# A change to a kernel

A Trainium2 kernel in raw Bass for eight cores. Each change is traced through the code before it is run; then its result is given, and at the end why.

## The inputs

From the reference program:

~~~python
kernel_name = 'mk_sandwich_d1_jaxref_2048_8c7254'
def setup_inputs(seed: int = 0):
    np.random.seed(seed)
    _w = jnp.asarray
    def _L0_attn_setup():
        import jax, jax.numpy as jnp
        import numpy as np
        HIDDEN = 2048
        HEADS = 16
        HEAD_DIM = HIDDEN // HEADS
        NEG = -10000000000.0
        key = jax.random.key(seed)
        k1, k2, k3 = jax.random.split(key, 3)
        x = jax.random.normal(k1, (2, 2048, HIDDEN), dtype=jnp.float32)
        w_qkv = jax.random.normal(k2, (HIDDEN, 3 * HIDDEN), dtype=jnp.float32) / np.sqrt(HIDDEN)
        w_out = jax.random.normal(k3, (HIDDEN, HIDDEN), dtype=jnp.float32) / np.sqrt(HIDDEN)
        return {'x': x, 'w_qkv': w_qkv, 'w_out': w_out}
    _L0_attn_in = _L0_attn_setup()
    def _L0_ffn_setup():
        import jax, jax.numpy as jnp
        import numpy as np
        NUM_EXPERTS = 8
        RANK = 16
        TOP_K = 2
        SCALING = 32.0 / RANK
        IN_F = 2048
        OUT_F = 2048
        key = jax.random.key(seed)
        k1, k2, k3, k4, k5 = jax.random.split(key, 5)
        B, T = (4, 2048)
        x = jax.random.normal(k1, (B, T, IN_F), dtype=jnp.float32)
        bound_w = 1.0 / np.sqrt(IN_F)
        weight = jax.random.uniform(k2, (OUT_F, IN_F), jnp.float32, -bound_w, bound_w)
        lora_A = jax.random.uniform(k3, (NUM_EXPERTS, RANK, IN_F), jnp.float32, -bound_w, bound_w)
        lora_B = 0.02 * jax.random.normal(k4, (NUM_EXPERTS, OUT_F, RANK), dtype=jnp.float32)
        router_w = jax.random.uniform(k5, (NUM_EXPERTS, IN_F), jnp.float32, -bound_w, bound_w)
        return {'x': x, 'weight': weight, 'lora_A': lora_A, 'lora_B': lora_B, 'router_w': router_w}
    _L0_ffn_in = _L0_ffn_setup()
    _d = {
        "L0_attn_x": _L0_attn_in["x"],
        "L0_attn_w_qkv": _L0_attn_in["w_qkv"],
        "L0_attn_w_out": _L0_attn_in["w_out"],
        "L0_ffn_weight": _L0_ffn_in["weight"],
        "L0_ffn_lora_A": _L0_ffn_in["lora_A"],
        "L0_ffn_lora_B": _L0_ffn_in["lora_B"],
        "L0_ffn_router_w": _L0_ffn_in["router_w"],
    }
    _x0 = _d["L0_attn_x"]
    _d["L0_attn_x"] = jax.random.normal(jax.random.fold_in(jax.random.key(seed), 1), (8, 2048, 2048), dtype=_x0.dtype)
    del _x0
    return _d
~~~

## The kernel

This version passes the check below. Parts that the changes do not touch are left out, as marked.

~~~python
import numpy as np
import ml_dtypes
import concourse.bass as bass
import concourse.mybir as mybir
from concourse.bass_utils import run_bass_kernel_spmd
from contextlib import ExitStack
F32 = mybir.dt.float32
BF16 = mybir.dt.bfloat16
AF = mybir.ActivationFunctionType
ALU = mybir.AluOpType
AX = mybir.AxisListType
S = 2048
D = 2048
H = 16
DH = 128
NT = 16
NCH = 16
EXP_BIAS = -20.0
EPS = 1e-5
QSCALE = float(1.0 / np.sqrt(128.0))
UNITS = []
for _b in range(4):
# ... lines 23 to 27 left out
NU = len(UNITS)
AT = {u: i for i, u in enumerate(UNITS)}
# ... lines 30 to 32 left out
RING = 20
def unit_of_tile(x):
    i = 0
    while SC0[i + 1] <= x:
        i += 1
    return i
def score_bank(x):
    return (4, 5)[x % 2] if x >= SC0[NU - 1] else (4, 5, 2)[x % 3]
def score_bank_before(x):
    for y in range(x - 1, max(x - 6, -1), -1):
        if score_bank(y) == score_bank(x):
            return y + 1
    return 0
def av_bank(a):
    return 6 if a >= 4 * (NU - 1) - 1 or a % 2 == 0 else 3
STEPS_UNIT = 12
STEPS_LAST = 12
LN_STEPS = {4: (0, 0), 6: (0, 1), 8: (1, 0), 10: (1, 1)}
def steps(i):
    return STEPS_LAST if i == NU else STEPS_UNIT
def scores_at(i, k):
    if i < 1:
        return []
    n = SC0[i] - SC0[i - 1]
    return [j for j in range(n) if j * 10 // n == k]
def av_at(i, k):
    out = []
    if i >= 2 and k == 0:
        out.append((i - 2, 3))
    if 1 <= i and 9 <= k <= 11:
        out.append((i - 1, k - 9))
    return out
PE_TILES = 8
VW = 144
def build_program():
    nc = bass.Bass("TRN2", target_bir_lowering=False,
                   dynamic_dma_scratch_size=16384)
    x_in = nc.dram_tensor("x", [S, D], F32, kind="ExternalInput").ap()
    wqkv = nc.dram_tensor("wqkv", [H, D, 384], F32, kind="ExternalInput").ap()
    w_out = nc.dram_tensor("w_out", [D, D], F32, kind="ExternalInput").ap()
    weightT = nc.dram_tensor("weightT", [D, D], F32, kind="ExternalInput").ap()
    ra_in = nc.dram_tensor("ra", [D, 136], F32, kind="ExternalInput").ap()
    bflat_in = nc.dram_tensor("bflat", [128, D], F32, kind="ExternalInput").ap()
    out = nc.dram_tensor("out", [S, D], F32, kind="ExternalOutput").ap()
# ... lines 77 to 84 left out
    with ExitStack() as st:
        en = st.enter_context
        def sem(name):
            return nc.alloc_semaphore(name)
        R1 = en(nc.sbuf_tensor("R1", [128, 32768], BF16))
        R2 = en(nc.sbuf_tensor("R2", [128, 32768], BF16))
        R3 = en(nc.sbuf_tensor("R3", [128, 38912], BF16))
        cbuf = en(nc.sbuf_tensor("cbuf", [128, 544], mybir.dt.uint8))
        sst = en(nc.sbuf_tensor("sst", [128, 8 * 32], F32))
        srcp = en(nc.sbuf_tensor("srcp", [128, 4], F32))
        PS = en(nc.psum_tensor("PS", [128, 4096], F32))
# ... lines 96 to 98 left out
        EBIAS = scon[:, 0:1]
        EPSC = scon[:, 1:2]
        wbf = R3[:, 0:12288]
# ... lines 102 to 104 left out
        Vaug = R3[:, 18432:23040]
        expT = R3[:, 23040:33280]
        att = R3[:, 33280:34304]
        xln = R3[:, 34304:38400]
        wT = R3[:, 6144:38912]
        xr = [R3[:, 2048 * s:2048 * s + 2048].bitcast(F32) for s in range(3)]
        xstage = [R2[:, 16384 + 4096 * s:16384 + 4096 * s + 4096].bitcast(F32)
                  for s in range(4)]
# ... lines 113 to 121 left out
        snm = small[:, 32:34]
        x2s = R1[:, 16384:20480].bitcast(F32)
        ost = [R1[:, 20480:24576].bitcast(F32), R1[:, 24576:28672].bitcast(F32)]
        def bank(n, w=512):
            return PS[:, 512 * n:512 * n + w]
        def tbank(n):
            return PS[:, 512 * n:512 * n + 512].bitcast(BF16)
        def xt_bank(g):
            return 7 - g if g < 8 else 7
        def slot(x):
            return expT[:, 512 * (x % RING):512 * (x % RING) + 512]
        ld_const = sem("ld_const")
        ld_x = [sem("ld_x%d" % s) for s in range(4)]
        ld_w = [sem("ld_w0"), sem("ld_w1")]
        ld_wo = [sem("ld_wo%d" % q) for q in range(4)]
        ld_xr = [sem("ld_xr%d" % s) for s in range(3)]
        ld_wt = sem("ld_wt")
        ld_ra = sem("ld_ra")
        ld_b = sem("ld_b")
        st_out = [sem("st_out0"), sem("st_out1")]
        x_stats = sem("x_stats")
        x_aggr = sem("x_aggr")
        x_log = sem("x_log")
        x_rstd = sem("x_rstd")
        xn_done = sem("xn_done")
        xt_done = sem("xt_done")
        xt_copied = sem("xt_copied")
        xd_moved = [sem("xd_moved0"), sem("xd_moved1")]
        ones_set = sem("ones_set")
# ... lines 151 to 161 left out
        wo_dead = sem("wo_dead")
# ... lines 163 to 168 left out
        x2_done = sem("x2_done")
# ... lines 170 to 186 left out
        f_shift = sem("f_shift")
        rs_done = sem("rs_done")
        o_done = sem("o_done")
        last_sum = sem("last_sum")
        last_dve = sem("last_dve")
        last_act = sem("last_act")
        last_pool = sem("last_pool")
        def bn(s, f):
            return sst[:, 32 * s + 6 * f:32 * s + 6 * f + 6]
        def bns(s):
            return sst[:, 32 * s:32 * s + 24]
        def mv(s):
            return sst[:, 32 * s + 24:32 * s + 26]
        def mean(s):
            return sst[:, 32 * s + 24:32 * s + 25]
        def var(s):
            return sst[:, 32 * s + 25:32 * s + 26]
        def lnv(s):
            return sst[:, 32 * s + 26:32 * s + 27]
        def rstd(s):
            return sst[:, 32 * s + 27:32 * s + 28]
        def shift(s):
            return sst[:, 32 * s + 28:32 * s + 29]
        def pair(q):
            return (2, 4, 6)[q % 3]
        def moved(n):
            return 16 * (n // 2 + 1)
        def sp_program(e):
            def load_x(t):
                if t >= 4:
                    e.wait_ge(xn_done, t - 3)
                e.dma_start(out=xstage[t % 4],
                            in_=x_in[128 * t:128 * t + 128, :]
                            ).then_inc(ld_x[t % 4], 16)
            def turn_tokens(t):
                b, o = t // 4, 128 * (t % 4)
                e.wait_ge(xn_done, t + 1)
                e.dma_start(
                    out=R1[:, 8192 * b:8192 * b + 8192]
                    .rearrange("p (c f) -> p c f", f=512)[:, :, o:o + 128],
                    in_=xln[:, 2048 * (t % 2):2048 * (t % 2) + 2048],
                    transpose=True).then_inc(xd_moved[t % 2], 16)
            def turn_v(i):
                h, b = UNITS[i]
                e.wait_ge(qkv_copied, 3 * i + 3)
                if i == 0:
                    e.wait_ge(ones_set, 1)
                if h >= 2:
                    e.wait_ge(av_done, 4 * (AT[(h - 2, 3)] + 1))
                v = 16 * VW * (h % 2) + VW * 4 * b
                e.dma_start(
                    out=Vaug[:, v:v + 4 * VW]
                    .rearrange("p (k f) -> p k f", f=VW)[:, :, 0:128],
                    in_=VTs[:, 512 * (i % 2):512 * (i % 2) + 512],
                    transpose=True).then_inc(v_moved[i % 2], 16)
            def turn_att(i):
                h, b = UNITS[i]
                e.wait_ge(att_done, 4 * i + 4)
                if b >= 2:
                    e.wait_ge(xn_done, NT)
                e.dma_start(
                    out=R2[:].rearrange("p (t f) -> p t f", f=2048)
                    [:, 4 * b:4 * b + 4, 128 * h:128 * h + 128],
                    in_=att[:, 512 * (i % 2):512 * (i % 2) + 512],
                    transpose=True).then_inc(at_moved[i % 2], 16)
            def load_xr(q):
                if q >= 3:
                    e.wait_ge(x2_done, q - 2)
                e.dma_start(out=xr[q % 3],
                            in_=x_in[128 * (q // 2):128 * (q // 2) + 128,
                                     1024 * (q % 2):1024 * (q % 2) + 1024]
                            ).then_inc(ld_xr[q % 3], 16)
            def turn_x2(t):
                e.wait_ge(x2n_done, t + 1)
                if t < 2:
                    e.wait_ge(wo_dead, t + 1)
                else:
                    e.wait_ge(ff_done, 4 * (t - 2) + 4)
                e.dma_start(
                    out=x2T[t % 2].rearrange("p (c f) -> p c f", f=128),
                    in_=xln2[t % 2], transpose=True).then_inc(x2_moved[t % 2], 16)
            def store(t):
                e.wait_ge(o_done, 2 * t + 2)
                e.dma_start(out=out[128 * t:128 * t + 128, :], in_=ost[t % 2]
                            ).then_inc(st_out[t % 2], 16)
            e.dma_start(out=cbuf[:], in_=consts_t.ap()).then_inc(ld_const, 16)
            for t in range(9):
                load_x(t)
            for i in range(NU + 1):
                if i >= 1:
                    turn_v(i - 1)
                if i == NU:
                    e.wait_ge(qkv_done, 3 * (AT[(14, 3)] + 1))
                    for q in range(3):
                        load_xr(q)
                if i >= 2:
                    turn_att(i - 2)
                for t in (5 + 2 * i, 6 + 2 * i):
                    if t + 4 < NT:
                        load_x(t + 4)
                    if PE_TILES <= t < NT:
                        turn_tokens(t)
            turn_att(NU - 1)
            for q in range(3, 2 * NT):
                load_xr(q)
            turn_x2(0)
            turn_x2(1)
            for t in range(1, NT):
                if t + 1 < NT:
                    turn_x2(t + 1)
                store(t - 1)
            for f in (0, 2, 1, 3):
                if f < 2:
                    e.wait_ge(last_dve, f + 1)
                else:
                    e.wait_ge(last_pool, f - 1)
                e.dma_start(out=out[128 * (NT - 1):128 * NT, 512 * f:512 * f + 512],
                            in_=ost[1][:, 512 * f:512 * f + 512]
                            ).then_inc(st_out[1], 16)
            e.wait_ge(st_out[0], 16 * 8)
            e.wait_ge(st_out[1], 16 * 11)
        def pool_program(e):
            for h in range(H):
                p = h % 2
                if h >= 2:
                    e.wait_ge(qkv_done, 3 * (AT[(h - 2, 3)] + 1))
                e.dma_start(
                    out=wbf[:, 6144 * p:6144 * p + 6144]
                    .rearrange("p (x f) -> p x f", f=384),
                    in_=wqkv[h].rearrange("(x p) f -> p x f", p=128)
                ).then_inc(ld_w[p], 16)
            for q in range(4):
                e.wait_ge(qkv_done, 3 * (AT[(15, q)] + 1))
                for f in range(4):
                    e.dma_start(
                        out=R1[:, 8192 * q:8192 * q + 8192]
                        .rearrange("p (x f) -> p x f", f=2048)
                        [:, :, 512 * f:512 * f + 512],
                        in_=w_out[512 * q:512 * q + 512, 512 * f:512 * f + 512]
                        .rearrange("(x p) f -> p x f", p=128)
                    ).then_inc(ld_wo[q], 16)
            for hh in range(2):
                if hh == 0:
                    e.wait_ge(av_done, 4 * NU)
                else:
                    e.wait_ge(at_moved[0], moved(NU - 2))
                    e.wait_ge(at_moved[1], moved(NU - 1))
                for f in range(4):
                    e.dma_start(
                        out=wT[:, 16384 * hh:16384 * hh + 16384]
                        .rearrange("p (x f) -> p x f", f=2048)
                        [:, :, 512 * f:512 * f + 512],
                        in_=weightT[1024 * hh:1024 * hh + 1024,
                                    512 * f:512 * f + 512]
                        .rearrange("(x p) f -> p x f", p=128)
                    ).then_inc(ld_wt, 16)
            e.wait_ge(wo_dead, 1)
            e.dma_start(out=sra.rearrange("p (x f) -> p x f", f=136),
                        in_=ra_in.rearrange("(x p) f -> p x f", p=128)
                        ).then_inc(ld_ra, 16)
            e.wait_ge(x2_moved[0], moved(0))
            for f in range(4):
                e.dma_start(out=sbf[:, 512 * f:512 * f + 512],
                            in_=bflat_in[:, 512 * f:512 * f + 512]
                            ).then_inc(ld_b, 16)
            t = NT - 1
            e.wait_ge(st_out[t % 2], 16 * (t // 2))
            for f in (2, 3):
                e.wait_ge(last_act, f - 1)
                e.tensor_tensor(ost[t % 2][:, 512 * f:512 * f + 512],
                                x2s[:, 512 * f:512 * f + 512],
                                R2[:, 2048 * t + 512 * f:2048 * t + 512 * f + 512],
                                ALU.add).then_inc(last_pool)
        def pe_program(e):
            def token_transposes(g):
                t, f = g // 2, g % 2
                e.wait_ge(xn_done, t + 1)
                if g >= 8:
                    e.wait_ge(xt_copied, g)
                to = tbank(xt_bank(g))
                for j in range(8):
                    c = 2048 * (t % 2) + 1024 * f + 128 * j
                    ins = e.transpose(to[:, 128 * j:128 * j + 128],
                                      xln[:, c:c + 128], sid)
                ins.then_inc(xt_done)
            def project(i, k):
                h, b = UNITS[i]
                m = k // 4
                g = 3 * i + m
                if k == 0:
                    e.wait_ge(ld_w[h % 2], 16 * (h // 2 + 1))
                    if b < 2:
                        e.wait_ge(xt_copied, 8 * b + 8)
                    else:
                        e.wait_ge(xd_moved[0], moved(4 * b + 2 - PE_TILES))
                        e.wait_ge(xd_moved[1], moved(4 * b + 3 - PE_TILES))
                if k % 4 == 0 and g >= 2:
                    e.wait_ge(qkv_copied, g - 1)
                to = bank(g % 2)
                for c in range(4 * (k % 4), 4 * (k % 4) + 4):
                    w = 6144 * (h % 2) + 384 * c + 128 * m
                    x = 8192 * b + 512 * c
                    ins = e.matmul(to, wbf[:, w:w + 128], R1[:, x:x + 512],
                                   start=(c == 0), stop=(c == 15))
                if k % 4 == 3:
                    ins.then_inc(qkv_done)
            def score(i, j):
                h, b = UNITS[i]
                x = SC0[i] + j
                if j == 0:
                    e.wait_ge(qkv_copied, 3 * i + 2)
                before = score_bank_before(x)
                if before:
                    e.wait_ge(exp_done, before)
                o = 128 * max(j - 4 * b, 0)
                kq = 2048 * (h % 2) + 128 * j
                q = 512 * (i % 2)
                e.matmul(bank(score_bank(x))[:, o:512], Kb[:, kq:kq + 128],
                         Qr[:, q + o:q + 512], start=True, stop=True
                         ).then_inc(sc_done)
            def attend(i, u):
                h, b = UNITS[i]
                a = 4 * i + u
                last = 4 * b + u
                e.wait_ge(v_moved[i % 2], moved(i))
                e.wait_ge(exp_done, SC0[i] + last + 1)
                e.wait_ge(mask_done, a + 1)
                if a >= 4 * (NU - 1) - 1:
                    e.wait_ge(att_done, a)
                elif a >= 2:
                    e.wait_ge(att_done, a - 1)
                to = bank(av_bank(a))
                for j in range(last + 1):
                    v = 16 * VW * (h % 2) + VW * j
                    ins = e.matmul(to[:, 0:129],
                                   slot(SC0[i] + j)[:, 128 * u:128 * u + 128],
                                   Vaug[:, v:v + 129],
                                   start=(j == 0), stop=(j == last))
                ins.then_inc(av_done)
            def heads_turned(b):
                n = AT[(15, b)]
                e.wait_ge(at_moved[n % 2], moved(n))
                e.wait_ge(at_moved[(n - 1) % 2], moved(n - 1))
            def out_project(t, c, f):
                return e.matmul(bank(4 * (t % 2) + f),
                                R2[:, 2048 * t + 128 * c:
                                   2048 * t + 128 * c + 128],
                                R1[:, 2048 * c + 512 * f:
                                   2048 * c + 512 * f + 512],
                                start=(c == 0), stop=(c == 15))
# ... lines 437 to 439 left out
            for i in range(NU + 1):
                for k in range(steps(i)):
# ... lines 442 to 449 left out
                        if k % 4 == 0:
                            e.wait_ge(ld_wo[k // 4], 64)
                        for f in range(4):
                            out_project(0, k, f)
                    for j in scores_at(i, k):
                        score(i - 1, j)
                    if i < 2 and k in LN_STEPS:
                        d, f = LN_STEPS[k]
                        token_transposes(2 * (4 + 2 * i + d) + f)
                    for n, u in av_at(i, k):
                        attend(n, u)
            e.wait_ge(exp_done, SC0[NU])
            for c in range(12):
                out_project(1, c, 0)
            attend(NU - 1, 3)
# ... lines 465 to 478 left out
            for t in range(2, NT):
                e.wait_ge(x2_done, 2 * (t - 2) + 2)
                if t % 4 == 0:
                    heads_turned(t // 4)
# ... lines 483 to 487 left out
                else:
                    for c in range(NCH):
                        for f in range(4):
                            ins = out_project(t, c, f)
                            if c == 15:
                                ins.then_inc(op_done)
                        if c in (4, 8):
                            ins.then_inc(wo_dead)
            def feed(t, f):
                q = 2 * t + f // 2
                if f % 2 == 0:
                    if q >= 3:
                        e.wait_ge(o_done, q - 2)
                    elif q >= 1:
                        e.wait_ge(x2_done, 2 * NT)
                to = bank(pair(q) + f % 2)
                for c in range(NCH):
                    if f == 1 and c == 6 and t >= 1:
                        turn_u(t)
                    e.matmul(to, x2T[t % 2][:, 128 * c:128 * c + 128],
                             wT[:, 2048 * c + 512 * f:2048 * c + 512 * f + 512],
                             start=(c == 0), stop=False)
            def route(t):
                if t == 0:
                    e.wait_ge(ld_ra, 16)
                if t >= 1:
                    e.wait_ge(ut_copied, t)
                for c in range(NCH):
                    ins = e.matmul(bank(1)[:, 0:136],
                                   x2T[t % 2][:, 128 * c:128 * c + 128],
                                   sra[:, 136 * c:136 * c + 136],
                                   start=(c == 0), stop=(c == 15))
                ins.then_inc(aux_done)
            def turn_u(t):
                e.wait_ge(u_done, t + 1)
                e.transpose(tbank(1)[:, 0:128], su, sid).then_inc(ut_done)
            def feed_experts(t, f):
                q = 2 * t + f // 2
                e.matmul(bank(pair(q) + f % 2), sut,
                         sbf[:, 512 * f:512 * f + 512],
                         start=False, stop=True).then_inc(ff_done)
# ... lines 529 to 552 left out
        def dve_program(e):
            def x_statistics(t):
                e.wait_ge(ld_x[t % 4], 16 * (t // 4 + 1))
                for f in range(4):
                    ins = e.bn_stats(bn(t % 2, f),
                                     xstage[t % 4][:, 512 * f:512 * f + 512])
                ins.then_inc(x_stats)
                e.wait_ge(x_stats, t + 1)
                e.bn_aggr(mv(t % 2), bns(t % 2)).then_inc(x_aggr)
            def x_norm(t):
                e.wait_ge(x_aggr, t + 1)
                e.wait_ge(x_rstd, t + 1)
                if t >= 2:
                    if t - 2 < PE_TILES:
                        e.wait_ge(xt_done, 2 * (t - 2) + 2)
                    else:
                        e.wait_ge(xd_moved[t % 2], moved(t - 2 - PE_TILES))
                e.tensor_scalar(xln[:, 2048 * (t % 2):2048 * (t % 2) + 2048],
                                xstage[t % 4], mean(t % 2), rstd(t % 2),
                                ALU.subtract, ALU.mult).then_inc(xn_done)
            def copy_projection(i, m):
                h, b = UNITS[i]
                g = 3 * i + m
                e.wait_ge(qkv_done, g + 1)
                if m == 0:
                    if i >= 2:
                        e.wait_ge(sc_done, SC0[i - 1])
                    e.tensor_scalar(Qr[:, 512 * (i % 2):512 * (i % 2) + 512],
                                    bank(g % 2), QSCALE, None, ALU.mult
                                    ).then_inc(qkv_copied)
                elif m == 1:
                    if h >= 2:
                        e.wait_ge(sc_done, SC0[AT[(h - 2, 3)] + 1])
                    k = 2048 * (h % 2) + 512 * b
                    e.tensor_copy(Kb[:, k:k + 512], bank(g % 2)
                                  ).then_inc(qkv_copied)
                else:
                    if i >= 2:
                        e.wait_ge(v_moved[i % 2], moved(i - 2))
                    e.tensor_copy(VTs[:, 512 * (i % 2):512 * (i % 2) + 512],
                                  bank(g % 2)).then_inc(qkv_copied)
            def mask(i, s):
                _, b = UNITS[i]
                x = SC0[i] + 4 * b + s
                e.wait_ge(exp_done, x + 1)
                d = slot(x)[:, 128 * s:128 * s + 128]
                e.tensor_tensor(d, d, stri, ALU.mult).then_inc(mask_done)
            def norm_att(i, u):
                a = 4 * i + u
                r = a % 4
                e.wait_ge(av_done, a + 1)
                e.reciprocal(srcp[:, r:r + 1], bank(av_bank(a))[:, 128:129]
                             ).then_inc(rcp_done)
                e.wait_ge(rcp_done, a + 1)
                if i >= 2:
                    e.wait_ge(at_moved[i % 2], moved(i - 2))
                d = 512 * (i % 2) + 128 * u
                e.tensor_scalar(att[:, d:d + 128], bank(av_bank(a))[:, 0:128],
                                srcp[:, r:r + 1], None, ALU.mult
                                ).then_inc(att_done)
            for t in range(4):
                x_statistics(t)
                x_norm(t)
            e.memset(Vaug, 1.0).then_inc(ones_set)
            x_statistics(4)
            x_norm(4)
            for i in range(NU + 1):
                for k in range(steps(i)):
                    if i < 6 and k == 0:
                        x_statistics(5 + 2 * i)
                    if i < 6 and k == 2:
                        x_norm(5 + 2 * i)
                    if i < 5 and k == 5:
                        x_statistics(6 + 2 * i)
                    if i < 5 and k == 7:
                        x_norm(6 + 2 * i)
                    if i >= 1 and k >= 1:
                        _, b = UNITS[i - 1]
                        for j in scores_at(i, k - 1):
                            if j >= 4 * b:
                                mask(i - 1, j - 4 * b)
                    if i < NU and k % 4 == 3:
                        copy_projection(i, k // 4)
                    for n, u in av_at(i, k):
                        norm_att(n, u)
            norm_att(NU - 1, 3)
            def o_statistics(t):
                s = 2 + t % 2
                for f in range(4):
                    e.wait_ge(op_done, 4 * t + f + 1)
                    ins = e.bn_stats(bn(s, f), bank(4 * (t % 2) + f))
                ins.then_inc(o_stats)
                e.wait_ge(o_stats, t + 1)
                e.bn_aggr(mv(s), bns(s)).then_inc(o_aggr)
                e.wait_ge(o_aggr, t + 1)
                e.wait_ge(o_rstd, t + 1)
                e.tensor_scalar(shift(s), mean(s), rstd(s), -1.0, ALU.mult,
                                ALU.mult).then_inc(o_shift)
            def o_apply(t):
                s = 2 + t % 2
                for hf in range(2):
                    q = 2 * t + hf
                    e.wait_ge(xs_done, q + 1)
                    e.scalar_tensor_tensor(
                        R2[:, 2048 * t + 1024 * hf:2048 * t + 1024 * hf + 1024],
                        bank(4 * (t % 2) + 2 * hf, 1024), rstd(s), xr[q % 3],
                        ALU.mult, ALU.add).then_inc(x2_done)
            def n_statistics(t):
                s = 4 + t % 2
                e.wait_ge(x2_done, 2 * t + 2)
                for f in range(4):
                    ins = e.bn_stats(bn(s, f), R2[:, 2048 * t + 512 * f:
                                                  2048 * t + 512 * f + 512])
                ins.then_inc(n_stats)
                e.wait_ge(n_stats, t + 1)
                e.bn_aggr(mv(s), bns(s)).then_inc(n_aggr)
            def n_norm(t):
                s = 4 + t % 2
                e.wait_ge(n_aggr, t + 1)
                e.wait_ge(n_rstd, t + 1)
                if t < 2:
                    e.wait_ge(wo_dead, t + 1)
                else:
                    e.wait_ge(x2_moved[t % 2], moved(t - 2))
                e.tensor_scalar(xln2[t % 2], R2[:, 2048 * t:2048 * t + 2048],
                                mean(s), rstd(s), ALU.subtract, ALU.mult
                                ).then_inc(x2n_done)
            for t in range(NT):
                if t == NT - 1:
                    n_norm(0)
                    n_norm(1)
                o_statistics(t)
                o_apply(t)
                if t in (6, 7):
                    n_statistics(t - 6)
            def f_statistics(t, f):
                s = 6 + t % 2
                e.wait_ge(ff_done, 4 * t + f + 1)
                ins = e.bn_stats(bn(s, f), bank(pair(2 * t + f // 2) + f % 2))
                if f == 3:
                    ins.then_inc(f_stats)
                    e.wait_ge(f_stats, t + 1)
                    e.bn_aggr(mv(s), bns(s)).then_inc(f_aggr)
            def f_shifts(t):
                s = 6 + t % 2
                e.wait_ge(f_aggr, t + 1)
                e.wait_ge(f_rstd, t + 1)
                e.tensor_scalar(shift(s), mean(s), rstd(s), -1.0, ALU.mult,
                                ALU.mult).then_inc(f_shift)
            def f_apply(t):
                s = 6 + t % 2
                if t >= 2:
                    e.wait_ge(st_out[t % 2], 16 * (t // 2))
                for hf in range(2):
                    e.wait_ge(rs_done, 2 * t + hf + 1)
                    e.scalar_tensor_tensor(
                        ost[t % 2][:, 1024 * hf:1024 * hf + 1024],
                        bank(pair(2 * t + hf), 1024), rstd(s),
                        x2s[:, 1024 * hf:1024 * hf + 1024],
                        ALU.mult, ALU.add).then_inc(o_done)
            def route(t):
                e.wait_ge(aux_done, t + 1)
                e.max(stop8, bank(1)[:, 0:8]).then_inc(rt_step)
                e.wait_ge(rt_step, 7 * t + 1)
                e.tensor_scalar(snm[:, 0:1], stop8[:, 0:1], -1.0, None,
                                ALU.mult).then_inc(rt_step)
                e.tensor_scalar(ssel, bank(1)[:, 0:8], stop8[:, 1:2], None,
                                ALU.is_ge).then_inc(rt_step)
            def weigh(t):
                e.wait_ge(rt_step, 7 * t + 3)
                e.wait_ge(e8_done, t + 1)
                e.tensor_tensor(sw8, se8, ssel, ALU.mult).then_inc(rt_step)
                e.wait_ge(rt_step, 7 * t + 4)
                e.reduce_sum(snm[:, 1:2], sw8, axis=AX.X).then_inc(rt_step)
# ... lines 727 to 734 left out
                e.tensor_tensor(
                    su.rearrange("p (e r) -> p e r", r=16),
                    bank(1)[:, 8:136].rearrange("p (e r) -> p e r", r=16),
                    sw8.unsqueeze(2).broadcast_to([128, 8, 16]),
                    ALU.mult).then_inc(u_done)
            e.wait_ge(op_done, 4 * NT)
            for t in range(NT):
# ... lines 742 to 754 left out
                if t + 2 < NT:
                    n_norm(t + 2)
            f_statistics(NT - 1, 2)
            f_statistics(NT - 1, 3)
            f_shifts(NT - 1)
            t = NT - 1
            e.wait_ge(f_shift, NT)
            e.wait_ge(st_out[t % 2], 16 * (t // 2))
            for f in range(2):
                e.scalar_tensor_tensor(
                    ost[t % 2][:, 512 * f:512 * f + 512],
                    bank(pair(2 * t) + f), rstd(6 + t % 2),
                    R2[:, 2048 * t + 512 * f:2048 * t + 512 * f + 512],
                    ALU.mult, ALU.add).then_inc(last_sum)
            for f in range(2):
                d = ost[t % 2][:, 512 * f:512 * f + 512]
                e.wait_ge(last_sum, f + 1)
                e.tensor_scalar(d, d, shift(6 + t % 2), None, ALU.add
                                ).then_inc(last_dve)
        def act_program(e):
            def x_root(t):
                s = t % 2
                e.wait_ge(x_aggr, t + 1)
                e.activation(lnv(s), var(s), AF.Ln, bias=EPSC, scale=1.0
                             ).then_inc(x_log)
                e.wait_ge(x_log, t + 1)
                e.activation(rstd(s), lnv(s), AF.Exp, scale=-0.5
                             ).then_inc(x_rstd)
            def copy_tokens(g):
                t, f = g // 2, g % 2
                b, o = t // 4, 128 * (t % 4)
                e.wait_ge(xt_done, g + 1)
                e.activation(
                    R1[:, 8192 * b:8192 * b + 8192]
                    .rearrange("p (c f) -> p c f", f=512)
                    [:, 8 * f:8 * f + 8, o:o + 128],
                    tbank(xt_bank(g)).rearrange("p (c f) -> p c f", f=128),
                    AF.Copy).then_inc(xt_copied)
            def exponential(i, j):
                _, b = UNITS[i]
                x = SC0[i] + j
                e.wait_ge(sc_done, x + 1)
                if x >= RING:
                    e.wait_ge(av_done, 4 * (unit_of_tile(x - RING) + 1))
                o = 128 * max(j - 4 * b, 0)
                e.activation(slot(x)[:, o:512], bank(score_bank(x))[:, o:512],
                             AF.Exp, bias=EBIAS, scale=1.0).then_inc(exp_done)
            e.wait_ge(ld_const, 16)
            for t in range(4):
                x_root(t)
                copy_tokens(2 * t)
                copy_tokens(2 * t + 1)
            x_root(4)
            for i in range(NU + 1):
                for k in range(steps(i)):
                    for j in scores_at(i, k):
                        exponential(i - 1, j)
                    if i < 6 and k == 1:
                        x_root(5 + 2 * i)
                    if i < 5 and k == 6:
                        x_root(6 + 2 * i)
                    if i < 2 and k in LN_STEPS:
                        d, f = LN_STEPS[k]
                        copy_tokens(2 * (4 + 2 * i + d) + f)
            def o_root(t):
                s = 2 + t % 2
                e.wait_ge(o_aggr, t + 1)
                e.activation(lnv(s), var(s), AF.Ln, bias=EPSC, scale=1.0
                             ).then_inc(o_log)
                e.wait_ge(o_log, t + 1)
                e.activation(rstd(s), lnv(s), AF.Exp, scale=-0.5
                             ).then_inc(o_rstd)
            def n_root(t):
                s = 4 + t % 2
                e.wait_ge(n_aggr, t + 1)
                e.activation(lnv(s), var(s), AF.Ln, bias=EPSC, scale=1.0
                             ).then_inc(n_log)
                e.wait_ge(n_log, t + 1)
                e.activation(rstd(s), lnv(s), AF.Exp, scale=-0.5
                             ).then_inc(n_rstd)
            def f_root(t):
                s = 6 + t % 2
                e.wait_ge(f_aggr, t + 1)
                e.activation(lnv(s), var(s), AF.Ln, bias=EPSC, scale=1.0
                             ).then_inc(f_log)
                e.wait_ge(f_log, t + 1)
                e.activation(rstd(s), lnv(s), AF.Exp, scale=-0.5
                             ).then_inc(f_rstd)
            def shift_x(t):
                for hf in range(2):
                    q = 2 * t + hf
                    e.wait_ge(ld_xr[q % 3], 16 * (q // 3 + 1))
                    e.wait_ge(o_shift, t + 1)
                    e.activation(xr[q % 3], xr[q % 3], AF.Identity,
                                 bias=shift(2 + t % 2), scale=1.0
                                 ).then_inc(xs_done)
            def shift_x2(t):
                for hf in range(2):
                    e.wait_ge(f_shift, t + 1)
                    if t >= 1:
                        e.wait_ge(o_done, 2 * (t - 1) + hf + 1)
                    e.activation(x2s[:, 1024 * hf:1024 * hf + 1024],
                                 R2[:, 2048 * t + 1024 * hf:
                                    2048 * t + 1024 * hf + 1024],
                                 AF.Identity, bias=shift(6 + t % 2), scale=1.0
                                 ).then_inc(rs_done)
# ... lines 861 to 866 left out
            for t in range(NT):
# ... lines 868 to 870 left out
                e.activation(se8, bank(1)[:, 0:8], AF.Exp, bias=snm[:, 0:1],
                             scale=1.0).then_inc(e8_done)
                if t >= 1:
                    shift_x2(t - 1)
# ... lines 875 to 877 left out
                if t + 2 < NT:
                    n_root(t + 2)
            f_root(NT - 1)
            t = NT - 1
            e.wait_ge(f_shift, NT)
            e.wait_ge(o_done, 2 * t)
            for f in (2, 3):
                e.activation(x2s[:, 512 * f:512 * f + 512],
                             bank(pair(2 * t + 1) + f - 2), AF.Identity,
                             bias=shift(6 + t % 2), scale=rstd(6 + t % 2)
                             ).then_inc(last_act)
        with nc.Block() as block:
            block.sync(sp_program)
            block.gpsimd(pool_program)
            block.vector(dve_program)
            block.scalar(act_program)
            block.tensor(pe_program)
    return nc
_NC_CACHE = {}
def _get_program():
    if "p" not in _NC_CACHE:
        _NC_CACHE["p"] = build_program()
    return _NC_CACHE["p"]
# ... lines 901 to 924 left out
~~~

## The check

Each version is built for the chip and then run in the instruction-level simulator with its race detector on. The run must end, and the outputs must be finite and agree with the reference within bounds. A version can fail by a data race, a semaphore race, a deadlock, NaN or inf, wrong values, a read of memory that it has not written, or a refusal by the build. The simulator fills memory that was never written with NaN and refuses most reads of bytes that still belong to an earlier tile.

## Change 1, to the kernel above

~~~diff
--- before.py
+++ after.py
@@ -47,7 +47,13 @@
     return 6 if a >= 4 * (NU - 1) - 1 or a % 2 == 0 else 3
 STEPS_UNIT = 12
 STEPS_LAST = 12
-LN_STEPS = {4: (0, 0), 6: (0, 1), 8: (1, 0), 10: (1, 1)}
+LN_STEPS = {1: (4, 0), 2: (4, 1), 4: (5, 0), 5: (5, 1),
+            7: (6, 0), 8: (6, 1), 10: (7, 0), 11: (7, 1)}
+X_STATS = {(0, 4): 5, (1, 3): 6, (1, 7): 7}
+X_NORM = {(0, 6): 5, (1, 5): 6, (1, 9): 7}
+for _i in range(2, 6):
+    X_STATS[_i, 0], X_STATS[_i, 5] = 2 * _i + 4, 2 * _i + 5
+    X_NORM[_i, 2], X_NORM[_i, 7] = 2 * _i + 4, 2 * _i + 5
 def steps(i):
     return STEPS_LAST if i == NU else STEPS_UNIT
 def scores_at(i, k):
@@ -190,7 +196,6 @@
         last_sum = sem("last_sum")
         last_dve = sem("last_dve")
         last_act = sem("last_act")
-        last_pool = sem("last_pool")
         def bn(s, f):
             return sst[:, 32 * s + 6 * f:32 * s + 6 * f + 6]
         def bns(s):
@@ -214,13 +219,13 @@
         def sp_program(e):
             def load_x(t):
                 if t >= 4:
-                    e.wait_ge(xn_done, t - 3)
+                    e.wait_ge(xn_done, 2 * (t - 3))
                 e.dma_start(out=xstage[t % 4],
-                            in_=x_in[128 * t:128 * t + 128, :]
-                            ).then_inc(ld_x[t % 4], 16)
+                            in_=x_in[128 * t:128 * t + 128, :],
+                            max_dma_last_dim=2048).then_inc(ld_x[t % 4], 16)
             def turn_tokens(t):
                 b, o = t // 4, 128 * (t % 4)
-                e.wait_ge(xn_done, t + 1)
+                e.wait_ge(xn_done, 2 * t + 2)
                 e.dma_start(
                     out=R1[:, 8192 * b:8192 * b + 8192]
                     .rearrange("p (c f) -> p c f", f=512)[:, :, o:o + 128],
@@ -243,7 +248,7 @@
                 h, b = UNITS[i]
                 e.wait_ge(att_done, 4 * i + 4)
                 if b >= 2:
-                    e.wait_ge(xn_done, NT)
+                    e.wait_ge(xn_done, 2 * NT)
                 e.dma_start(
                     out=R2[:].rearrange("p (t f) -> p t f", f=2048)
                     [:, 4 * b:4 * b + 4, 128 * h:128 * h + 128],
@@ -270,7 +275,9 @@
                 e.dma_start(out=out[128 * t:128 * t + 128, :], in_=ost[t % 2]
                             ).then_inc(st_out[t % 2], 16)
             e.dma_start(out=cbuf[:], in_=consts_t.ap()).then_inc(ld_const, 16)
-            for t in range(9):
+            for t in range(8):
+                if t == 6:
+                    e.wait_ge(ld_w[1], 16)
                 load_x(t)
             for i in range(NU + 1):
                 if i >= 1:
@@ -281,25 +288,26 @@
                         load_xr(q)
                 if i >= 2:
                     turn_att(i - 2)
-                for t in (5 + 2 * i, 6 + 2 * i):
+                for t in (4 + 2 * i, 5 + 2 * i):
+                    if PE_TILES <= t < NT:
+                        turn_tokens(t)
                     if t + 4 < NT:
                         load_x(t + 4)
-                    if PE_TILES <= t < NT:
-                        turn_tokens(t)
             turn_att(NU - 1)
-            for q in range(3, 2 * NT):
+            for q in range(3, 2 * NT - 1):
                 load_xr(q)
             turn_x2(0)
+            load_xr(2 * NT - 1)
             turn_x2(1)
             for t in range(1, NT):
                 if t + 1 < NT:
                     turn_x2(t + 1)
                 store(t - 1)
-            for f in (0, 2, 1, 3):
-                if f < 2:
-                    e.wait_ge(last_dve, f + 1)
+            for f in range(4):
+                if f < 3:
+                    e.wait_ge(last_act, f + 2)
                 else:
-                    e.wait_ge(last_pool, f - 1)
+                    e.wait_ge(last_dve, 1)
                 e.dma_start(out=out[128 * (NT - 1):128 * NT, 512 * f:512 * f + 512],
                             in_=ost[1][:, 512 * f:512 * f + 512]
                             ).then_inc(st_out[1], 16)
@@ -308,13 +316,17 @@
         def pool_program(e):
             for h in range(H):
                 p = h % 2
+                if h == 1:
+                    e.wait_ge(ld_x[3], 16)
                 if h >= 2:
                     e.wait_ge(qkv_done, 3 * (AT[(h - 2, 3)] + 1))
-                e.dma_start(
-                    out=wbf[:, 6144 * p:6144 * p + 6144]
-                    .rearrange("p (x f) -> p x f", f=384),
-                    in_=wqkv[h].rearrange("(x p) f -> p x f", p=128)
-                ).then_inc(ld_w[p], 16)
+                for hh in range(2):
+                    e.dma_start(
+                        out=wbf[:, 6144 * p + 3072 * hh:6144 * p + 3072 * hh + 3072]
+                        .rearrange("p (x f) -> p x f", f=384),
+                        in_=wqkv[h, 1024 * hh:1024 * hh + 1024, :]
+                        .rearrange("(x p) f -> p x f", p=128)
+                    ).then_inc(ld_w[p], 16)
             for q in range(4):
                 e.wait_ge(qkv_done, 3 * (AT[(15, q)] + 1))
                 for f in range(4):
@@ -340,7 +352,7 @@
                                     512 * f:512 * f + 512]
                         .rearrange("(x p) f -> p x f", p=128)
                     ).then_inc(ld_wt, 16)
-            e.wait_ge(wo_dead, 1)
+            e.wait_ge(wo_dead, 2)
             e.dma_start(out=sra.rearrange("p (x f) -> p x f", f=136),
                         in_=ra_in.rearrange("(x p) f -> p x f", p=128)
                         ).then_inc(ld_ra, 16)
@@ -349,18 +361,10 @@
                 e.dma_start(out=sbf[:, 512 * f:512 * f + 512],
                             in_=bflat_in[:, 512 * f:512 * f + 512]
                             ).then_inc(ld_b, 16)
-            t = NT - 1
-            e.wait_ge(st_out[t % 2], 16 * (t // 2))
-            for f in (2, 3):
-                e.wait_ge(last_act, f - 1)
-                e.tensor_tensor(ost[t % 2][:, 512 * f:512 * f + 512],
-                                x2s[:, 512 * f:512 * f + 512],
-                                R2[:, 2048 * t + 512 * f:2048 * t + 512 * f + 512],
-                                ALU.add).then_inc(last_pool)
         def pe_program(e):
             def token_transposes(g):
                 t, f = g // 2, g % 2
-                e.wait_ge(xn_done, t + 1)
+                e.wait_ge(xn_done, g + 1)
                 if g >= 8:
                     e.wait_ge(xt_copied, g)
                 to = tbank(xt_bank(g))
@@ -374,12 +378,14 @@
                 m = k // 4
                 g = 3 * i + m
                 if k == 0:
-                    e.wait_ge(ld_w[h % 2], 16 * (h // 2 + 1))
+                    e.wait_ge(ld_w[h % 2], 32 * (h // 2 + 1))
                     if b < 2:
-                        e.wait_ge(xt_copied, 8 * b + 8)
+                        e.wait_ge(xt_copied, 8 * b + 7)
                     else:
                         e.wait_ge(xd_moved[0], moved(4 * b + 2 - PE_TILES))
                         e.wait_ge(xd_moved[1], moved(4 * b + 3 - PE_TILES))
+                if k == 2 and b < 2:
+                    e.wait_ge(xt_copied, 8 * b + 8)
                 if k % 4 == 0 and g >= 2:
                     e.wait_ge(qkv_copied, g - 1)
                 to = bank(g % 2)
@@ -453,9 +459,9 @@
                             out_project(0, k, f)
                     for j in scores_at(i, k):
                         score(i - 1, j)
-                    if i < 2 and k in LN_STEPS:
-                        d, f = LN_STEPS[k]
-                        token_transposes(2 * (4 + 2 * i + d) + f)
+                    if i == 1 and k in LN_STEPS:
+                        t, f = LN_STEPS[k]
+                        token_transposes(2 * t + f)
                     for n, u in av_at(i, k):
                         attend(n, u)
             e.wait_ge(exp_done, SC0[NU])
@@ -491,7 +497,7 @@
                             ins = out_project(t, c, f)
                             if c == 15:
                                 ins.then_inc(op_done)
-                        if c in (4, 8):
+                        if c in (1, 6):
                             ins.then_inc(wo_dead)
             def feed(t, f):
                 q = 2 * t + f // 2
@@ -567,9 +573,12 @@
                         e.wait_ge(xt_done, 2 * (t - 2) + 2)
                     else:
                         e.wait_ge(xd_moved[t % 2], moved(t - 2 - PE_TILES))
-                e.tensor_scalar(xln[:, 2048 * (t % 2):2048 * (t % 2) + 2048],
-                                xstage[t % 4], mean(t % 2), rstd(t % 2),
-                                ALU.subtract, ALU.mult).then_inc(xn_done)
+                for f in range(2):
+                    d = 2048 * (t % 2) + 1024 * f
+                    e.tensor_scalar(xln[:, d:d + 1024],
+                                    xstage[t % 4][:, 1024 * f:1024 * f + 1024],
+                                    mean(t % 2), rstd(t % 2),
+                                    ALU.subtract, ALU.mult).then_inc(xn_done)
             def copy_projection(i, m):
                 h, b = UNITS[i]
                 g = 3 * i + m
@@ -610,22 +619,19 @@
                 e.tensor_scalar(att[:, d:d + 128], bank(av_bank(a))[:, 0:128],
                                 srcp[:, r:r + 1], None, ALU.mult
                                 ).then_inc(att_done)
+            e.memset(Vaug.rearrange("p (k f) -> p k f", f=VW)[:, :, 128:129], 1.0
+                     ).then_inc(ones_set)
             for t in range(4):
                 x_statistics(t)
                 x_norm(t)
-            e.memset(Vaug, 1.0).then_inc(ones_set)
             x_statistics(4)
             x_norm(4)
             for i in range(NU + 1):
                 for k in range(steps(i)):
-                    if i < 6 and k == 0:
-                        x_statistics(5 + 2 * i)
-                    if i < 6 and k == 2:
-                        x_norm(5 + 2 * i)
-                    if i < 5 and k == 5:
-                        x_statistics(6 + 2 * i)
-                    if i < 5 and k == 7:
-                        x_norm(6 + 2 * i)
+                    if (i, k) in X_STATS and i >= 2:
+                        x_statistics(X_STATS[i, k])
+                    if (i, k) in X_NORM and i >= 2:
+                        x_norm(X_NORM[i, k])
                     if i >= 1 and k >= 1:
                         _, b = UNITS[i - 1]
                         for j in scores_at(i, k - 1):
@@ -633,6 +639,10 @@
                                 mask(i - 1, j - 4 * b)
                     if i < NU and k % 4 == 3:
                         copy_projection(i, k // 4)
+                    if (i, k) in X_STATS and i < 2:
+                        x_statistics(X_STATS[i, k])
+                    if (i, k) in X_NORM and i < 2:
+                        x_norm(X_NORM[i, k])
                     for n, u in av_at(i, k):
                         norm_att(n, u)
             norm_att(NU - 1, 3)
@@ -679,9 +689,10 @@
                                 ).then_inc(x2n_done)
             for t in range(NT):
                 if t == NT - 1:
-                    n_norm(0)
                     n_norm(1)
                 o_statistics(t)
+                if t == NT - 2:
+                    n_norm(0)
                 o_apply(t)
                 if t in (6, 7):
                     n_statistics(t - 6)
@@ -760,17 +771,16 @@
             t = NT - 1
             e.wait_ge(f_shift, NT)
             e.wait_ge(st_out[t % 2], 16 * (t // 2))
-            for f in range(2):
+            for f in range(3):
                 e.scalar_tensor_tensor(
                     ost[t % 2][:, 512 * f:512 * f + 512],
-                    bank(pair(2 * t) + f), rstd(6 + t % 2),
+                    bank(pair(2 * t + f // 2) + f % 2), rstd(6 + t % 2),
                     R2[:, 2048 * t + 512 * f:2048 * t + 512 * f + 512],
                     ALU.mult, ALU.add).then_inc(last_sum)
-            for f in range(2):
-                d = ost[t % 2][:, 512 * f:512 * f + 512]
-                e.wait_ge(last_sum, f + 1)
-                e.tensor_scalar(d, d, shift(6 + t % 2), None, ALU.add
-                                ).then_inc(last_dve)
+            e.wait_ge(last_act, 1)
+            e.tensor_tensor(ost[t % 2][:, 1536:2048], x2s[:, 1536:2048],
+                            R2[:, 2048 * t + 1536:2048 * t + 2048],
+                            ALU.add).then_inc(last_dve)
         def act_program(e):
             def x_root(t):
                 s = t % 2
@@ -809,13 +819,11 @@
                 for k in range(steps(i)):
                     for j in scores_at(i, k):
                         exponential(i - 1, j)
-                    if i < 6 and k == 1:
-                        x_root(5 + 2 * i)
-                    if i < 5 and k == 6:
-                        x_root(6 + 2 * i)
-                    if i < 2 and k in LN_STEPS:
-                        d, f = LN_STEPS[k]
-                        copy_tokens(2 * (4 + 2 * i + d) + f)
+                    if i == 1 and k in LN_STEPS:
+                        t, f = LN_STEPS[k]
+                        copy_tokens(2 * t + f)
+                    if (i, k) in X_STATS:
+                        x_root(X_STATS[i, k])
             def o_root(t):
                 s = 2 + t % 2
                 e.wait_ge(o_aggr, t + 1)
@@ -881,10 +889,13 @@
             t = NT - 1
             e.wait_ge(f_shift, NT)
             e.wait_ge(o_done, 2 * t)
-            for f in (2, 3):
-                e.activation(x2s[:, 512 * f:512 * f + 512],
-                             bank(pair(2 * t + 1) + f - 2), AF.Identity,
-                             bias=shift(6 + t % 2), scale=rstd(6 + t % 2)
+            e.activation(x2s[:, 1536:2048], bank(pair(2 * t + 1) + 1), AF.Identity,
+                         bias=shift(6 + t % 2), scale=rstd(6 + t % 2)
+                         ).then_inc(last_act)
+            for f in range(3):
+                d = ost[t % 2][:, 512 * f:512 * f + 512]
+                e.wait_ge(last_sum, f + 1)
+                e.activation(d, d, AF.Identity, bias=shift(6 + t % 2), scale=1.0
                              ).then_inc(last_act)
         with nc.Block() as block:
             block.sync(sp_program)
~~~

### Trace

1. The hunks, in order.
- `LN_STEPS` now covers tiles 4 to 7. `X_STATS` and `X_NORM` are new schedule tables.
- `last_pool` is removed.
- SP: the `xn_done` counts double, because x_norm now increments twice per tile. `load_x` takes `max_dma_last_dim`. There is a new wait on `ld_w[1]`. The order of loads, turns and final stores changes.
- Pool: each head's weights go as two DMAs on `ld_w[p]`. There is a new wait on `ld_x[3]`. `sra` waits for `wo_dead` 2. The final adds leave Pool.
- PE: `token_transposes` waits g+1, `ld_w` 32 per head, `xt_copied` 8b+7 then 8b+8 at k == 2. `wo_dead` increments after c = 1 and 6.
- DVE: x_norm in halves, memset of one Vaug column, new x schedule, `n_norm(0)` earlier, new tail.
- ACT: new x_root and copy schedule, new tail on `ost` and `x2s`.

2. `xn_done` units. Tile t ends at 2t+2. `load_x(t)` reuses tile t-4's stage and waits `2 * (t - 3)`: t=4 waits 2 and t=15 waits 24, the second half of tile 11. `turn_tokens` waits 2t+2. `turn_att` waits 32. `token_transposes(g)` reads half f of tile t and waits g+1 = 2t+f+1, exactly that half. The visible counts agree.

3. Could the x schedule deadlock at i=1? PE at k=1,2 turns tile 4 (g=8,9), and at k=4,5 tile 5, normed at (0,6). DVE `x_norm(6)` at (1,5) needs `xt_done` 10, given at k=2. PE at k=7 needs `xn_done` 13 from that norm. `x_norm(7)` at (1,9) needs `xt_done` 12, given at k=5, and PE at k=10 needs 15. ACT runs `x_root(6)` at (1,3) and `x_root(7)` at (1,7) after `copy_tokens(12)`. Every requirement points backwards.
In the middle, `x_norm(10)` at (3,2) needs `xd_moved[0]` 16 from `turn_tokens(8)`, which SP issues at i=2 after `x_norm(8)` at (2,2). At the end, tiles 14 and 15 are normed at (5,2) and (5,7), and SP turns them at i=5.

4. Vaug. The memset writes column 128 of 32 blocks of 144 (4608 elements). `attend` reads `v:v+129`. Columns 0 to 127 come from `turn_v`, whose first issue waits `ones_set`, so `v_moved` carries the column too. No NaN is read.

5. Does the split wait in `project` hold for its operands? For b=0, k=0 and k=1 read chunks 0 to 7. Those are the f=0 halves, and the last of them is g=6, so 7 copies suffice for R1. Chunks 8 to 15 start at k=2, which waits 8. R1 is covered.

6. Is the output bank covered as well? `project(0, 0)` has g = 0, so `to = bank(g % 2)` is bank 0, and its first matmul has start=True. `if k % 4 == 0 and g >= 2` adds no wait at g=0.
`xt_bank` returns `7 - g if g < 8`: g=6 uses bank 1 and g=7 uses bank 0. `copy_tokens(7)` on ACT reads `tbank(xt_bank(7))`, bank 0, over all 512 words, and raises `xt_copied` from 7 to 8. The old wait of 8 put that read before the first projection. The new wait of 7 shows only that copies 0 to 6 ended.

7. Does anything else order that read before the matmul? The only other wait in `project` ahead of k=0's matmuls is `ld_w[0]` 32, raised by Pool's weight DMAs, which wait for nothing from ACT. PE queue order places only the transpose of g=7 before the matmul, not ACT's copy. The wait for 8 at k=2 follows eight matmuls into bank 0.
So a TensorE write and a ScalarE read of bank 0 on all 128 partitions are unordered. The Trainium skill (PSUM page) states that two engines on one bank and quadrant at once raise `PSUM_COLLISION`, and that matmuls have to be semaphore-guarded by bank. The copied tokens of tile 3's second half could also be overwritten. For b=1, g=15 sits in bank 7 and does not touch banks 0 and 1, so this exposure is in unit 0 alone.

8. The weight semaphore. Each head raises `ld_w[p]` by two DMAs, and `project` waits 32 per head, a full count. SP's `e.wait_ge(ld_w[1], 16)` before `load_x(6)`, however, is half of 32: two DMAs in flight share the semaphore. The Trainium skill (DMA page) says early engine completions of the second can fill the count of the first. No byte is read on the strength of that wait; it only paces loads. It is nevertheless a wait that either DMA's increments can meet, so it is a second candidate. It makes no cycle: Pool waits `ld_x[3]`, issued earlier by SP without condition.

9. `wo_dead`. After c=1, R1 up to 4096 is dead; after c=6, up to 14336. The `x2T`, `xln2`, `sra` and `sbf` addresses are in lines left out, so that fit is not decided here. `n_norm(0)` now sits before `o_apply(14)`. PE's tile 15, if it is the one giving the increment, needs `x2_done` 28 from `o_apply(13)`, which precedes it, so the printed part forms no cycle.

10. The tail. `pair(30)` is 2 and `pair(31)` is 4. DVE reads banks 2, 3, 4 and ACT reads bank 5. ACT writes `x2s[1536:2048]` after `o_done` 30, and DVE reads it after `last_act` 1. The in-place ACT adds on `ost` wait `last_sum` f+1, and SP stores wait `last_act` f+2 or `last_dve` 1. The `st_out` totals remain 8 and 11 DMAs. This closes.

11. Weighing. The bank 0 pair of step 6 lacks an ordering on every schedule, at the first projection matmul. The half-count wait of step 8 is also early, but guards no data, and head 1's weights are issued only after `ld_x[3]`, so their increments probably come around or after that matmul. The forecast is a data race on PSUM bank 0 between `copy_tokens(7)` and `project(0, 0)`, with a semaphore race on `ld_w[1]` as the runner-up.

Verdict before the run: it fails with a data race (chance of passing: 7 in 100).

### Result

The version failed with a semaphore race.

~~~text
SemaphoreRace: SP (I-55) waits for semaphore $106 ld_w1 >= 16, which can be met by Pool (I-592) (incremented it to 16) and also by Pool (I-593) (incremented it to 32): on hardware the wait may pass after either.
~~~

## Trying a fix

Step 8 found this: SP's I-55 is the `ld_w[1]` wait before `load_x(6)`, and Pool's I-592 and I-593 are head 1's two DMAs. The wait must count both, 32. Step 6's separate bank 0 fault is mended in `xt_bank`, which keeps the early start.

~~~diff
--- before.py
+++ after.py
@@ -134,5 +134,5 @@
             return PS[:, 512 * n:512 * n + 512].bitcast(BF16)
         def xt_bank(g):
-            return 7 - g if g < 8 else 7
+            return g if g < 8 else 7
         def slot(x):
             return expT[:, 512 * (x % RING):512 * (x % RING) + 512]
@@ -278,5 +278,5 @@
             for t in range(8):
                 if t == 6:
-                    e.wait_ge(ld_w[1], 16)
+                    e.wait_ge(ld_w[1], 32)
                 load_x(t)
             for i in range(NU + 1):
~~~

At 32 the wait needs both DMAs, and head 3's increments follow PE's own wait for 32. No cycle arises, since Pool needs only `load_x(3)`. With `xt_bank(7)` now 7, the late copy avoids bank 0, whose copy is the first counted; g=8 reuses bank 7 after `xt_copied` 8. Banks 1 to 6 are next written after the wait for 8. The left-out `x2T` and `xln2` addresses against the earlier `wo_dead` remain the main risk. Chance of passing: 80 in 100.

The patched version failed with a data race.

~~~text
PsumBankConflict: PSUM bank conflict (core 0): PE WRITE(PS) and the earlier DVE READ(PS) both use PSUM bank 2, partitions 0-31, and nothing orders them: the earlier instruction is DVE instruction #1204 and engine PE is only synchronized with DVE instructions through #1202. Two engines may not access one 2048-byte PSUM bank within the same 32-partition quadrant at the same time, reads included and whether or not their bytes overlap (here partitions 0-127 on DVE and 0-127 on PE): the bank is one single-ported RAM per partition and the hardware does not arbitrate. On trn2 the NEFF runs to completion and NRT reports TRAINIUM_NC_ERROR_TYPE_PSUM_COLLISION (NRT_EXEC_COMPLETED_WITH_ERR, code 1004), a colliding read can return corrupted data and a colliding Activation or DVE write is mostly dropped; measured for every pairing of a PE write, an Activation read or write and a DVE read or write in one block, clean across quadrants and across banks. Order the two with a semaphore wait, or put them on different banks. (neuron-cc's scheduler fences such pairs, in a pass concourse does not run; Tile
~~~

### A second try, on top of the first

The semaphore race is gone, and another fault that it hid now shows; the message's end is cut. Counting printed DVE instructions from 1, waits excluded, with 64 units, `o_apply(13)` ends at 1195 and `o_statistics(14)` at 1201; `n_norm(0)` is #1202 and `o_apply(14)` is 1203 and #1204. #1204 reads banks 2 and 3. The PE write is likely `feed(0, 0)`: `pair(0)` is 2 and q=0 has no wait in `feed`. PE's view through #1202 fits `x2n_done`, carried by `turn_x2(0)`. Change 1 moved `n_norm(0)` ahead of `o_apply(14)`, so that path lost the read. `route(0)` writes bank 1, read by 1203, and may have the same gap. An `x2_done` of 30 covers both; waiting there keeps the early `n_norm(0)`.

~~~diff
--- before.py
+++ after.py
@@ -507,4 +507,6 @@
                     elif q >= 1:
                         e.wait_ge(x2_done, 2 * NT)
+                    else:
+                        e.wait_ge(x2_done, 2 * NT - 2)
                 to = bank(pair(q) + f % 2)
                 for c in range(NCH):
@@ -517,4 +519,5 @@
                 if t == 0:
                     e.wait_ge(ld_ra, 16)
+                    e.wait_ge(x2_done, 2 * NT - 2)
                 if t >= 1:
                     e.wait_ge(ut_copied, t)
~~~

A count of 30 is reached only when both halves of `o_apply(14)` have ended, so banks 0 to 3 are read before PE's new writes. Counts 31 and 32 come later on the same engine. `o_apply(14)` needs nothing from `feed(0, 0)` or `route(0)`, so no cycle appears. Banks 4 to 7 keep their wait for 32. The remaining risk is a further fault in the left-out order of the feed-forward loop or in the new tail. Chance of passing: 84 in 100.

The patched version passed the check.

The patched version passes, in the simulator only; it was not run on a chip. The reported faults are cured, but no run tested the `xt_bank` hunk alone. The call order of `feed` and `route` is in left-out lines, so the `route` wait may be redundant. That the conflicting write is `feed(0, 0)`, reached through `turn_x2(0)`, is inferred as well: it fits the bank and the instruction numbers in the message, but PE's wait for tile 0's transposed input is not printed. Given up are releasing `load_x(6)` after half of head 1's weights and any start of tile 0's feed-forward matmuls during `o_apply(14)`.

## Why change 1 failed

The rule that decides the first failure comes from its message: a wait must not be one that either of two unordered increments can meet. Before the change each head's weights were one DMA, PE was the only waiter on that load in the printed code, and no wait asked for a middle value.

The second failure rests on the PSUM rule in its message: two engines may not use one bank in the same quadrant at once, whether or not their bytes overlap. Before the change `n_norm(0)` followed `o_apply(14)`, so tile 0's transposed input came after that read had ended its turn on DVE.

On a chip the early wait on `ld_w[1]` guards no bytes: `load_x(6)` writes `xstage[2]`, which `load_x` protects by `xn_done` >= 6. Only pacing would shift, so for this wait only the checker objects. The bank conflict, by contrast, is a fault that a chip can meet.

The trace in hindsight. Step 8 reached the first cause; step 11 then ranked it second. It assumed that a wait guarding no data counts for less, and that head 1's increments come "around or after" the first projection matmul. The check does not rank by harm: on every schedule, nothing orders the second DMA's increment after the wait or after the first DMA's increment.

Steps 6 and 7 describe a hazard that stands in the failing code: `xt_copied` 7 does not order `copy_tokens(7)`'s read of bank 0 before `project(0, 0)`. No run reported it, because the first run stopped at the semaphore race and the first patch already removed it. In the patched version g=7 uses bank 7, and bank 0 belongs to g=0, whose copy is counted in the 7.

Step 9 asked of the earlier `n_norm(0)` only whether it makes a cycle. It did not ask which PSUM reads the old order had placed before tile 0's input, and the second run reported that bank hazard. The patched version orders those reads by waiting on `x2_done` for `2 * NT - 2`.

Step 8's phrase "full count" for PE's 32 holds: every DMA of both halves for that head is needed for it. The patched SP wait now uses the same count.

To carry over. When one DMA is split into two on the same semaphore, check every wait on it: a threshold equal to the first part's share can be met by either part, unless the second part's increment is ordered after that wait or after the first part's increment. Without such an order the checker reports it even if the wait only paces work. When an instruction is moved earlier, check also which earlier reads and writes its semaphore had ordered by its old place.
